# A change to a kernel

A Trainium2 kernel in raw Bass. Each change is traced through the code before it is run; then its result is given, and at the end why.

## The inputs

From the reference program:

~~~python
kernel_name = 'mk_macaron_d1_jaxref_r8_ca2da3'
_drawn_inputs = setup_inputs
def setup_inputs(seed: int=0):
    np.random.seed(seed)
    _w = jnp.asarray
    def _L0_attn_setup():
        import jax, jax.numpy as jnp
        import numpy as np
        HEADS = 16
        def _split_heads(t, h):
            b, y, hd = t.shape
            d = hd // h
            return t.reshape(b, y, h, d).transpose(0, 2, 1, 3).reshape(b * h, y, d)
        def _merge_heads(t, b, h):
            bh, y, d = t.shape
            return t.reshape(b, h, y, d).transpose(0, 2, 1, 3).reshape(b, y, h * d)
        key = jax.random.key(seed)
        ks = jax.random.split(key, 5)
        B, S, D = (8, 512, 128)
        scale = 1.0 / np.sqrt(D)
        x = jax.random.normal(ks[0], (B, S, D), dtype=jnp.float32)
        Wq = jax.random.normal(ks[1], (D, D), dtype=jnp.float32) * scale
        Wk = jax.random.normal(ks[2], (D, D), dtype=jnp.float32) * scale
        Wv = jax.random.normal(ks[3], (D, D), dtype=jnp.float32) * scale
        Wo = jax.random.normal(ks[4], (D, D), dtype=jnp.float32) * scale
        return {'x': x, 'Wq': Wq, 'Wk': Wk, 'Wv': Wv, 'Wo': Wo}
    _L0_attn_in = _L0_attn_setup()
    def _L0_ffn_setup():
        import jax, jax.numpy as jnp
        import numpy as np
        B, S, DIM = (4, 256, 128)
        E, K, HID = (8, 2, 512)
        key = jax.random.key(seed)
        ks = jax.random.split(key, 8)
        init = lambda k, sh: jax.random.normal(k, sh, jnp.float32) * 0.02
        return {'x': jax.random.normal(ks[0], (B, S, DIM), jnp.float32), 'gate_w': init(ks[1], (DIM, E)), 'gate_b': jnp.zeros((E,), jnp.float32), 'w1': init(ks[2], (E, DIM, HID)), 'b1': jnp.zeros((E, HID), jnp.float32), 'w2': init(ks[3], (E, HID, DIM)), 'b2': jnp.zeros((E, DIM), jnp.float32), 'ws1': init(ks[4], (DIM, HID)), 'bs1': jnp.zeros((HID,), jnp.float32), 'ws2': init(ks[5], (HID, DIM)), 'bs2': jnp.zeros((DIM,), jnp.float32)}
    _L0_ffn_in = _L0_ffn_setup()
    _d = {'L0_attn_x': _L0_attn_in['x'], 'L0_attn_Wq': _L0_attn_in['Wq'], 'L0_attn_Wk': _L0_attn_in['Wk'], 'L0_attn_Wv': _L0_attn_in['Wv'], 'L0_attn_Wo': _L0_attn_in['Wo'], 'L0_ffn_gate_w': _L0_ffn_in['gate_w'], 'L0_ffn_gate_b': _L0_ffn_in['gate_b'], 'L0_ffn_w1': _L0_ffn_in['w1'], 'L0_ffn_b1': _L0_ffn_in['b1'], 'L0_ffn_w2': _L0_ffn_in['w2'], 'L0_ffn_b2': _L0_ffn_in['b2'], 'L0_ffn_ws1': _L0_ffn_in['ws1'], 'L0_ffn_bs1': _L0_ffn_in['bs1'], 'L0_ffn_ws2': _L0_ffn_in['ws2'], 'L0_ffn_bs2': _L0_ffn_in['bs2']}
    _x0 = _d['L0_attn_x']
    _d['L0_attn_x'] = jax.random.normal(jax.random.fold_in(jax.random.key(seed), 1), (32, 256, 128), dtype=_x0.dtype)
    del _x0
    return _d
def setup_inputs(seed=0):
    import zlib
    import numpy as np
    out = dict(_drawn_inputs(seed))
    spreads = {'L0_ffn_gate_b': (0.0, 0.1),
     'L0_ffn_b1': (0.0, 0.416),
     'L0_ffn_b2': (0.0, 0.1),
     'L0_ffn_bs1': (0.0, 0.317),
     'L0_ffn_bs2': (0.0, 0.1)}
    factors = {}
    for name, (base, spread) in spreads.items():
        noise = np.random.default_rng([zlib.crc32(name.encode()), seed]).standard_normal(out[name].shape)
        drawn = base * np.exp(spread * noise) if base else spread * noise
        out[name] = jnp.asarray(drawn.astype(out[name].dtype))
    for name, factor in factors.items():
        out[name] = (out[name] * factor).astype(out[name].dtype)
    return out
~~~

## The kernel

This version passes the check below. Parts that the changes do not touch are left out, as marked.

~~~python
from contextlib import ExitStack
import numpy as np
import concourse.bass as bass
from concourse import mybir
F32 = mybir.dt.float32
BF16 = mybir.dt.bfloat16
I32 = mybir.dt.int32
ALU = mybir.AluOpType
ACT = mybir.ActivationFunctionType
AX = mybir.AxisListType
P = 128
HEAD = 8
# ... lines 13 to 16 left out
TILES = 8
HALF = TILES // 2
SEQS = TILES // 2
CHUNK = TILES * P
BT = 4
BLOCK = BT * P
UT = 2
UNIT = UT * P
UNITS = BT // UT
# ... lines 26 to 35 stand in the diff
    HC = hidden // P
    NX = experts + 1
    SH = experts
    tokens = batch * seq
    groups = 2
    chunks = tokens // CHUNK
    per_group = chunks // groups
    gtok = tokens // groups
    SHARED = gtok // BLOCK
    ROUTED = (2 * gtok - experts) // UNIT + experts
    NB = -(-(SHARED * UNITS + ROUTED) // UNITS)
    NU = NB * UNITS
    ROUTED_AT = NU - ROUTED
    RT = ROUTED
    assert dim == P and seq == 2 * P and HC == 4
    assert NB % RING == 0 and SHARED % RING == 0 and SHARED >= AHEAD
    assert SHARED * UNITS <= ROUTED_AT < (SHARED + 1) * UNITS
    CAP = gtok + UNIT
    DUMMY = experts * CAP
    SROW = DUMMY + UNIT
    NR = SROW + gtok
# ... lines 57 to 63 stand in the diff
    HALF_SCALE = float(0.5 / np.sqrt(HEAD))
    with ExitStack() as ctx:
        def sb(name, shape, dt=F32):
            return ctx.enter_context(nc.sbuf_tensor(name, shape, dt))
        def sem(name):
            return ctx.enter_context(nc.semaphore(name))
        def psum(name, shape, dt=F32):
            return ctx.enter_context(nc.psum_tensor(name, shape, dt))
        xbuf = nc.dram_tensor("slots_in", [4 * NR, W], BF16, kind="Internal").ap()
        ybuf = [nc.dram_tensor(f"slots_out{g}", [NB * BLOCK, P], F32, kind="Internal").ap() for g in range(groups)]
        ytok = nc.dram_tensor("token_out", [UNUSED + RING * BLOCK, P], F32, kind="Internal").ap()
# ... lines 75 to 77 left out
        w2h = sb("w2h", [P, NX, HC * P], BF16)
        w2l = sb("w2l", [P, NX, HC * P], BF16)
        b1row = sb("b1row", [NX * HC, P])
        b1t = sb("b1t", [P, NX * HC])
        b2x = sb("b2x", [3 * 32, P])
        b2m = sb("b2m", [3 * 32, P])
        b2p = sb("b2p", [3 * 32, 3, P], BF16)
        b2rep = sb("b2rep", [3 * 32, BT, P], BF16)
        sel = sb("sel", [3 * 32, NX, P], BF16)
        wst = sb("wst", [P, 2, 2, hidden])
        watt = sb("watt", [P, 4, P])
        wqT = sb("wqT", [P, P])
        wkT = sb("wkT", [P, P])
        woT = sb("woT", [P, P])
# ... lines 92 to 98 stand in the diff
        rev = sb("rev", [P, experts])
        ecap = sb("ecap", [P, experts])
        mhalf = sb("mhalf", [P, TILES])
# ... lines 102 to 108 stand in the diff
        tokid = sb("tokid", [P, 2, TILES])
        xT = sb("xT", [P, RING, 2, BLOCK], BF16)
        g32 = sb("g32", [P, 2, HC, BLOCK])
        gl = sb("gl", [P, 2, HC, BLOCK], BF16)
        yout = sb("yout", [P, RING, BT, P])
        etab = sb("etab", [1, NE], I32)
        rtab = sb("rtab", [1, NE], I32)
        st6 = sb("st6", [P, TILES, 6])
        mv = sb("mv", [P, TILES, 2])
# ... lines 118 to 123 left out
        xhl = sb("xhl", [P, 2, TILES, W], BF16)
# ... lines 125 to 137 left out
        idx = sb("idx", [P, 2, K2], I32)
# ... lines 139 to 142 left out
        gix = sb("gix", [P, chunks, K2], I32)
        gidx = sb("gidx", [P, 2, K2], I32)
# ... lines 145 to 165 left out
        padrow = sb("padrow", [1, experts], I32)
        cnt_i = sb("cnt_i", [P, experts], I32)
        nb_i = sb("nb_i", [P, experts], I32)
        nb = sb("nb", [P, experts])
        cumm = sb("cumm", [1, experts, experts])
        cum = sb("cum", [1, experts])
        le = sb("le", [1, RT, experts])
        le2 = sb("le2", [1, RT, experts])
        en = sb("en", [1, RT])
        cp = sb("cp", [1, RT])
        bi = sb("bi", [1, RT])
# ... lines 177 to 185 stand in the diff
        wload = [sem(f"wload{i}") for i in range(2)]
        w_hi, w_lo = sem("w_hi"), sem("w_lo")
        aload = sem("aload")
        zeroed = sem("zeroed")
        const_ready, pool_order = sem("const_ready"), sem("pool_order")
# ... lines 191 to 197 stand in the diff
        y_stored = [sem(f"y_stored{i}") for i in range(RING)]
        ids_kept, returned = sem("ids_kept"), [sem(f"returned{i}") for i in range(RING)]
        tokens_back = [[sem(f"tokens_back{i}_{ch}") for ch in range(2)] for i in range(2)]
        dve_order = sem("dve_order")
        rstd_ready, xn_ready = sem("rstd_ready"), sem("xn_ready")
        xn_turned, xnT_ready = sem("xn_turned"), sem("xnT_ready")
        split_hi, split_lo = sem("split_hi"), sem("split_lo")
        gate_done, assign_ready, rank_done = sem("gate_done"), sem("assign_ready"), sem("rank_done")
        dlog_ready, edl_ready, idx_ready = sem("dlog_ready"), sem("edl_ready"), sem("idx_ready")
        scattered, shared_stored = [[sem(f"{what}{i}") for i in range(2)] for what in ("scattered", "shared_stored")]
        sums_ready, count_done, table_ready, padded = sem("sums_ready"), sem("count_done"), sem("table_ready"), sem("padded")
        gidx_ready, gathered = sem("gidx_ready"), [[sem(f"gathered{i}_{ch}") for ch in range(2)] for i in range(2)]
        shared_back, combined = [sem(f"shared_back{i}") for i in range(2)], sem("combined")
        gram_done, gram_sb, a_done, a_sb = sem("gram_done"), sem("gram_sb"), sem("a_done"), sem("a_sb")
        scores_done, hd_ready, exp_ready, prob_ready = sem("scores_done"), sem("hd_ready"), sem("exp_ready"), sem("prob_ready")
        ct_done, ct_sb, weff_done, weff_sb = sem("ct_done"), sem("ct_sb"), sem("weff_done"), sem("weff_sb")
        att_done, att_added = sem("att_done"), sem("att_added")
        stored, passed = sem("stored"), sem("passed")
# ... lines 216 to 251 left out
            return (L - 1, per_group - 1) if s == 0 else (L, s - 1)
        def chunk_of(L, s):
            return s + (L % groups) * per_group
        def parity(L, s):
            return (s + 1) % 2 if L == 0 else 0
        def wait_apart(eng, sem, value):
            eng.wait_ge(sem, value)
            eng.sem_inc(passed, 1)
# ... lines 260 to 276 stand in the diff
            return sum(16 * (UNITS if routed(m) else 1) for m in range(n % RING, n + 1, RING))
        def returns(n):
            return 16 + 16 * BT * ((n - STORED) // RING)
        def look_up(eng, table, n, most):
            return nc.values_load(table[0:1, bass.ds(n, 1)], engines=[eng.engine], min_val=0, max_val=most,
                                  skip_runtime_bounds_check_because="the table is built from counts that bound its values")
        def first_buffer(L):
            return (L * per_group) - 2
        def buffer_free(eng, sems, per_stage, L, s):
            if L == 0:
                if s >= 2:
                    eng.wait_ge(sems[parity(L, s)], per_stage + (0 if parity(L, s) else 16))
            else:
                eng.wait_ge(sems[0], s * per_stage + (first_buffer(L) * per_stage + 16))
        block = ctx.enter_context(nc.Block())
        @block.sync
# ... lines 293 to 299 stand in the diff
                             x_v[c]).then_inc(xload[min(c, per_group)], 16)
            def load_expert(n):
                e = SH if n == 0 else n - 1
                if n >= 2:
                    sp.wait_ge(w_lo, 2 * (n - 1))
                sp.dma_start(wst[:, n % 2, 0, :], ws1 if e == SH else w1[e]).then_inc(wload[n % 2], 16)
                sp.dma_start(wst[:, n % 2, 1, :].rearrange("p (j d) -> p j d", j=HC),
                             (ws2 if e == SH else w2[e]).rearrange("(j p) d -> p j d", p=P)).then_inc(wload[n % 2], 16)
            def store_shared(L, s):
                wait_apart(sp, split_lo, s + (L * per_group + 1))
                row = s * CHUNK + ((L * NR) + SROW)
                sp.dma_start(xbuf[bass.ds(row, CHUNK), :].rearrange("(p t) d -> p t d", t=TILES),
                             xhl[:, parity(L, s), :, :]).then_inc(shared_stored[parity(L, s)], 16)
# ... lines 313 to 321 stand in the diff
                        sp.wait_ge(shared_stored[parity(0, c)], 32 + (16 if parity(0, c) == 0 else 0) - (0 if c >= 2 else 16))
# ... lines 323 to 329 stand in the diff
                        sp.wait_ge(scattered[0], 16 * K2 * first_buffer(g + 1) + 16)
# ... lines 331 to 343 stand in the diff
                    row = look_up(sp, padrow, e, 4 * NR - UNIT)
                    sp.dma_start(xbuf[bass.ds(row, UNIT), :].rearrange("(p j) d -> p j d", j=UT), zero[:, :, :])\
                        .then_inc(padded, 16)
                sp.wait_ge(padded, 16 * experts * (L + 1))
            def fetch_shared(L, s):
                par = shared_buffer(L, s)
                if not (L == 5 and s == 1):
                    wait_apart(sp, combined, s + ((L - 2) * per_group + FREE - (1 if L == 5 and s > 1 else 0)))
                sp.dma_start(shared_rows(par), ybuf[L % groups][bass.ds(s * CHUNK, CHUNK), :].rearrange("(p t) d -> p t d", t=TILES))\
                    .then_inc(shared_back[par], 16)
            def fetch_tokens(s):
                for k in range(2):
                    row = k * gtok + s * CHUNK
                    sp.dma_start(yg[:, s % 2, k * TILES:(k + 1) * TILES, :],
                                 ytok[row:row + CHUNK, :].rearrange("(p t) d -> p t d", t=TILES))\
                        .then_inc(tokens_back[s % 2][k], 16)
            def store_chunk(L, s):
                c = chunk_of(L, s)
                wait_apart(sp, combined, s + ((L - 2) * per_group + FREE + 1))
                for b in range(SEQS):
                    src = X[:, bass.ds(c * TILES + 2 * b, 2), :]
                    dst = out[bass.ds(c * SEQS + b, 1)].rearrange("a (p j) d -> (a p) j d", j=2)
                    sp.dma_start(dst, src).then_inc(stored, 16)
            for c in range(per_group):
                load_x(c)
                if c == 0:
# ... lines 370 to 373 left out
                    sp.dma_start(b1row[0:experts * HC, :], b1.rearrange("e (j p) -> (e j) p", p=P)).then_inc(aload, 16)
                    sp.dma_start(b1row[experts * HC:NX * HC, :], bs1.rearrange("(j p) -> j p", p=P)).then_inc(aload, 16)
# ... lines 376 to 384 left out
            for g in range(1, 4):
                sp.dma_start(xbuf[g * NR + DUMMY:g * NR + DUMMY + UNIT, :].rearrange("(p j) d -> p j d", j=UT),
# ... lines 387 to 400 left out
            def chunk_part(L, h):
# ... lines 402 to 408 left out
                if L in (2, 3, 4) and s == 0 and h == 2:
                    for t in range(RING):
                        sp.wait_ge(y_stored[t], 16 * (NB // RING * (L - 1) + 1 + (t < 1)))
# ... lines 412 to 415 left out
            for L in range(1, 5):
                for u in range(NB):
# ... lines 418 to 423 left out
                    if n < STORED and first_routed:
                        store_block(n)
                    if n + AHEAD < TOTAL:
                        load_block(n + AHEAD)
                    if n < STORED and not first_routed:
                        store_block(n)
                    chunk_part(L, 2 * u + 1)
            for t in range(RING):
                sp.wait_ge(returned[t], returns(TOTAL + t))
# ... lines 433 to 442 left out
            for t in range(RING):
                sp.wait_ge(y_stored[t], 16 * (STORED // RING + 1))
            for t in range(RING):
                sp.wait_ge(block_in[t], landed(TOTAL - RING + t))
        @block.gpsimd
        def _(pool):
            pool.memset(zero[:, :, :], 0.0).then_inc(zeroed, 1)
            pool.wait_ge(zeroed, 1)
            pool.iota(row_ids(zero), [[1, UT]], base=UNUSED, channel_multiplier=UT).then_inc(const_ready, 1)
            order = [0]
            def put(inst):
                order[0] += 1
# ... lines 455 to 461 stand in the diff
            put(pool.memset(mask[:, :], 1.0))
            put(pool.memset(tri[:, :, :], 1.0))
            put(pool.memset(asum[:, :], 0.0))
            put(pool.memset(sel[:, :, :], 0.0))
            put(pool.iota(rev[:, :], [[-1, experts]], base=experts, channel_multiplier=0, allow_small_or_imprecise_dtypes=True))
            put(pool.iota(ecap[:, :], [[CAP, experts]], base=0, channel_multiplier=0, allow_small_or_imprecise_dtypes=True))
            put(pool.iota(nidx[:, :], [[1, RT]], base=0, channel_multiplier=0, allow_small_or_imprecise_dtypes=True))
            put(pool.iota(tokid[:, :, :], [[gtok, 2], [1, TILES]], base=0, channel_multiplier=TILES,
                          allow_small_or_imprecise_dtypes=True))
# ... lines 471 to 479 stand in the diff
                                   pattern=[[1, experts], [-1, experts]], channel_multiplier=0))
            mk = mask[:, :].rearrange("p (k i) -> p k i", i=HEAD)
            put(pool.affine_select(out=mk, in_=mk, compare_op=ALU.is_ge, fill=0.0, base=0,
                                   pattern=[[-HEAD, P // HEAD], [0, HEAD]], channel_multiplier=1))
            for r in range(0, 3 * 32, 32):
                pool.wait_ge(pool_order, order[0])
                put(pool.affine_select(out=sel[:, :, :], in_=sel[:, :, :], compare_op=ALU.not_equal, fill=1.0, base=-r,
                                       pattern=[[-1, NX], [0, P]], channel_multiplier=1))
            pool.wait_ge(pool_order, order[0])
            pool.affine_select(out=mk, in_=mk, compare_op=ALU.is_ge, fill=0.0, base=HEAD - 1,
                               pattern=[[HEAD, P // HEAD], [0, HEAD]], channel_multiplier=-1).then_inc(const_ready, 1)
            pool.dma_start(xbuf[DUMMY:DUMMY + UNIT, :].rearrange("(p j) d -> p j d", j=UT), zero[:, :, :]).then_inc(scattered[0], 16)
            pool.sem_inc(combined, FREE)
            def scatter(r, par, rows=range(K2), both=False):
                if rows[0] == 0:
                    pool.wait_ge(split_lo, r + 1)
                    wait_apart(pool, idx_ready, r + 1)
                for a in rows:
                    pool.indirect_dma_start(xbuf[:, :], bass.IndirectOffsetOnAxis(idx[:, par, a:a + 1], 0),
                                            xhl[:, a // TILES if both else par, a % TILES, :], None)\
                        .then_inc(scattered[par], 16)
            def gather(L, s, par=0, rows=range(K2)):
                k = s + (L - 2) * per_group
                c = chunk_of(L, s)
                if rows[0] == 0:
                    if par == 0:
                        pool.wait_ge(combined, k + FREE)
                    pool.tensor_copy(gidx[:, par, :], gix[:, bass.ds(c, 1), :].rearrange("p a k -> p (a k)"))\
# ... lines 508 to 510 left out
                for a in rows:
                    pool.indirect_dma_start(yg[:, par, a, :], None, ybuf[L % groups][:, :],
                                            bass.IndirectOffsetOnAxis(gidx[:, par, a:a + 1], 0))\
# ... lines 514 to 520 left out
            def outputs_stored(L):
                pool.wait_ge(table_ready, L - 1)
                for t in range(RING):
                    pool.wait_ge(y_stored[t], 16 * (NB // RING * (L - 1) + 1))
# ... lines 525 to 533 left out
            def return_block(n):
                wait_apart(pool, ids_kept, n - STORED + 1)
                wait_apart(pool, y_ready, n + (1 + FREE))
                for j in range(BT):
                    pool.indirect_dma_start(ytok[:, :], bass.IndirectOffsetOnAxis(oid[:, n % (2 * RING), j:j + 1], 0),
                                            yout[:, n % RING, j, :], None).then_inc(returned[n % RING], 16)
# ... lines 540 to 544 left out
            first_back = STORED + 3
            for n in range(STORED, TOTAL):
                return_block(n)
                if n >= first_back:
                    done, due = ((n - first_back + i) * between // (TOTAL - first_back - 4) for i in range(2))
                    for a in range(min(done, between), min(due, between)):
                        gather(4, 1 + a // K2, 0, range(a % K2, a % K2 + 1))
            for t in range(RING):
                pool.wait_ge(returned[t], returns(TOTAL + t))
            pool.wait_ge(scattered[0], 16 + 16 * K2 * first_buffer(4))
        @block.tensor
        def _(pe):
            pe.wait_ge(aload, 128)
            pe.wait_ge(const_ready, 2)
            for n, m in enumerate((0, 1, 3)):
                pe.transpose(c0[:, n, :], watt[:, m, :], idf[:, :])
            pe.transpose(c0[:, 3, 0:NX * HC], b1row[:, :], idf[0:NX * HC, 0:NX * HC]).then_inc(wT_ready, 1)
            pe.wait_ge(wT_sb, 4)
            def turn_half(n, h, bank=None):
                pe.wait_ge(xn_ready, n + 1)
                if h == 1 and bank is None:
                    pe.wait_ge(xnT_ready, n * 2 + 1)
                for t in range(HALF):
                    last = pe.transpose((bank or c0)[:, t, :], xn[:, h * HALF + t, :], idf[:, :])
                last.then_inc(xn_turned, 1)
# ... lines 570 to 572 left out
            def gate(n, r):
                pe.wait_ge(xnT_ready, n * 2 + 2)
                for t in range(TILES):
                    last = pe.matmul(c1[:, 0, t * experts:(t + 1) * experts], xnT[:, t * P:(t + 1) * P], gw[:, :],
                                     start=True, stop=True)
                last.then_inc(gate_done, 1)
            def rank(r):
# ... lines 580 to 583 left out
                for t in range(1, TILES):
                    last = pe.matmul(o[:, t:, :], onesb[:, :], assign[:, 0:TILES - t, :], start=False, stop=t == TILES - 1)
                last.then_inc(rank_done, 1)
# ... lines 587 to 589 left out
            def att_gram(n, t):
                pe.wait_ge(xn_ready, n + 1)
                for b in range(SEQS):
                    for j in range(2):
                        v = xn[:, 2 * b + j, :]
                        last = pe.matmul(c1[:, b, :], v, v, start=j == 0, stop=j == 1)
                last.then_inc(gram_done, 1)
            def att_product(ready, t, lhsT, rhs, done):
                pe.wait_ge(ready, t + 1)
                for b in range(SEQS):
                    last = pe.matmul(c1[:, b, :], lhsT[:, b, :], rhs, start=True, stop=True)
                last.then_inc(done, 1)
            def att_out(n, t):
                pe.wait_ge(weff_sb, t + 1)
                pe.wait_ge(xnT_ready, n * 2 + 2)
                for h, bank in enumerate((c0, c1)):
                    for a in range(HALF):
                        tile = h * HALF + a
# ... lines 608 to 620 stand in the diff
                return [look_up(pe, etab, n * UNITS + h, SH) for h in range(UNITS)]
            def at_expert(weights, e, cols):
                return weights[:, bass.ds(e, 1), cols].rearrange("p a d -> p (a d)")
# ... lines 624 to 635 stand in the diff
                        pe.matmul(bank[:, own], at_expert(w1h, e, cols), xT[:, slot, 1, own], start=False, stop=False)
                        last = pe.matmul(bank[:, own], at_expert(w1l, e, cols), xT[:, slot, 0, own], start=False, stop=True)
                    last.then_inc(up_done, 1)
            def down(n, es):
                g = n % 2
                bank = yps[g]
                tiles = BT // len(es)
                pe.wait_ge(y_ready, n + (FREE - 1))
                for h, e in enumerate(es):
                    own = slice(h * tiles, (h + 1) * tiles)
                    pe.matmul(bank[:, own, :].rearrange("p t d -> p (t d)"), at_expert(sel, e, slice(0, P)),
                              b2rep[:, own, :].rearrange("p t d -> p (t d)"), start=h == 0, stop=False)
                for j in range(HC):
                    if j % (HC // 2) == 0:
                        pe.wait_ge(lo_done, n * 2 + (1 + j // (HC // 2)))
                    cols = slice(j * P, (j + 1) * P)
                    for t in range(BT):
                        e = es[t // tiles]
                        gh = top_half(g32[:, g, j, t * P:(t + 1) * P])
                        pe.matmul(bank[:, t, :], gh, at_expert(w2h, e, cols), start=False, stop=False)
                        pe.matmul(bank[:, t, :], gh, at_expert(w2l, e, cols), start=False, stop=False)
                        last = pe.matmul(bank[:, t, :], gl[:, g, j, t * P:(t + 1) * P], at_expert(w2h, e, cols), start=False,
                                         stop=j == HC - 1 and t == BT - 1)
                last.then_inc(down_done, 1)
            pe.sem_inc(down_done, FREE)
            for s in range(per_group - 1):
# ... lines 662 to 668 stand in the diff
                    down(0, [SH])
                rank(s)
# ... lines 671 to 678 stand in the diff
                n0 = norm_count(L, s, 0)
                n1 = norm_count(L, s, 1)
                t_ = s + (L - 2) * per_group
                Lt, st = tail_of(L, s)
                n_last = norm_count(0, per_group - 1, 1)
                at = plan(L, s)
                if at.get("last_turn") == h:
                    turn_both(n_last)
# ... lines 687 to 710 left out
                if at.get("gate") == h:
                    gate(n1, s + L * per_group)
            experts_of = {n: [SH] for n in range(SHARED)}
            for n in range(TOTAL):
                L, u = n // NB + 1, n % NB
                if u == SHARED - 2:
                    pe.wait_ge(table_ready, L)
                    if L == 1:
# ... lines 719 to 726 stand in the diff
                if n + 1 < TOTAL:
                    down(n + 1, experts_of[n + 1])
                chunk_part(L, 2 * u + 1)
        @block.scalar
        def _(act):
            act.wait_ge(wT_ready, 1)
            for n, m in enumerate((wqT, wkT, woT)):
                act.activation(m[:, :], c0[:, n, :], ACT.Copy).then_inc(wT_sb, 1)
            act.activation(b1t[:, :], c0[:, 3, 0:NX * HC], ACT.Copy).then_inc(wT_sb, 1)
            def weights_high(n):
                e = SH if n == 0 else n - 1
                act.wait_ge(wload[n % 2], 32 * (n // 2 + 1))
                act.activation(w1h[:, e, :], wst[:, n % 2, 0, :], ACT.Copy).then_inc(w_hi, 1)
                act.activation(w2h[:, e, :], wst[:, n % 2, 1, :], ACT.Copy).then_inc(w_hi, 1)
            def split_high(L, s):
# ... lines 742 to 744 left out
                for k in copies(L, s):
                    last = act.activation(xhl[:, k, :, 0:P], xn[:, :, :], ACT.Copy)
                last.then_inc(split_hi, 1)
            def take_xnT(n, h, bank=None):
                act.wait_ge(xn_turned, n * 2 + (h + 2))
                act.activation(xnT[:, h * HALF * P:(h + 1) * HALF * P], (bank or c0)[:, :, :].rearrange("p t d -> p (t d)"), ACT.Copy)\
                    .then_inc(xnT_ready, 1)
            def take(done, t, dst, kept):
                act.wait_ge(done, t + 1)
                act.activation(dst[:, :, :], c1[:, :, :], ACT.Copy).then_inc(kept, 1)
            def gate_tanh(r):
                act.wait_ge(dlog_ready, r + 1)
                act.activation(edl[:, :], dlog[:, :], ACT.Tanh, scale=0.5).then_inc(edl_ready, 1)
            def head_tanh(t):
# ... lines 759 to 765 stand in the diff
                    if j == 0:
# ... lines 767 to 779 stand in the diff
                    act.wait_ge(y_stored[n % RING], 16 * (n // RING + 1))
                else:
                    act.wait_ge(y_stored[n % RING], 16 * (STORED // RING + 1))
                    act.wait_ge(returned[n % RING], returns(n))
                act.activation(yout[:, n % RING, :, :], yps[n % 2][:, :, :], ACT.Copy).then_inc(y_ready, 1)
# ... lines 785 to 791 stand in the diff
                take_xnT(norm_count(0, s, 1), 1, c1)
                for n in batch(s):
# ... lines 794 to 804 stand in the diff
                    gate_tanh(s)
            take_y(0)
            def chunk_part(L, h):
                s, h = chunk_at(L, h)
                n0 = norm_count(L, s, 0)
                n1 = norm_count(L, s, 1)
                t_ = s + (L - 2) * per_group
                Lt, st = tail_of(L, s)
# ... lines 813 to 837 left out
                if at.get("weff") == h:
                    take(weff_done, t_, weff, weff_sb)
                if at.get("turn1") == h:
                    take_xnT(n1, 0)
                    take_xnT(n1, 1, c1)
                if at.get("split") == h:
                    split_high(L, s)
            for n in range(TOTAL):
# ... lines 846 to 853 stand in the diff
                    else:
                        gelus(n + 2, [SH])
                chunk_part(L, 2 * u)
                if n + 1 < TOTAL:
                    take_y(n + 1)
                chunk_part(L, 2 * u + 1)
        @block.vector
        def _(dve):
            class Order:
                n = 0
            def step(inst):
                Order.n += 1
                inst.then_inc(dve_order, 1)
# ... lines 867 to 873 left out
            def split_bias():
# ... lines 875 to 883 left out
                for k in range(3):
                    rows = slice(32 * k, 32 * k + 32)
                    dve.tensor_copy(b2rep[rows, :, :], b2p[rows, k, :].unsqueeze(1).to_broadcast([32, BT, P])).then_inc(b2_ready, 1)
            def tile_of(c, t):
                return X[:, bass.ds(c * TILES + t, 1), :].rearrange("p a d -> p (a d)")
            def stats(c, n):
# ... lines 890 to 897 left out
                step(dve.tensor_scalar(rstd[:, :].bitcast(I32), ve[:, :].bitcast(I32), -0.5, float(ROOT_SEED), ALU.mult, ALU.add))
                step(dve.tensor_scalar(half_var[:, :], ve[:, :], -0.5, None, ALU.mult))
                for k in range(ROOT_ROUNDS):
# ... lines 901 to 905 left out
                    last = dve.scalar_tensor_tensor(rstd[:, :], sq[:, :], 1.5, rstd[:, :], ALU.add, ALU.mult)
                    if k < ROOT_ROUNDS - 1:
                        step(last)
                last.then_inc(rstd_ready, 1)
            def normalise(c, n):
                dve.wait_ge(rstd_ready, n + 1)
                dve.wait_ge(xn_turned, n * 2 + 1)
                for t in range(TILES):
                    last = dve.tensor_scalar(xn[:, t, :], tile_of(c, t),
                                             mv[:, t, 0:1], rstd[:, t:t + 1], ALU.subtract, ALU.mult)
                last.then_inc(xn_ready, 1)
            def split_low(L, s):
                dve.wait_ge(split_hi, s + (L * per_group + 1))
                if L == LAST:
                    for k in copies(L, s):
                        step(dve.tensor_scalar(row_ids(xhl[:, k, :, :]), tokid[:, k, :], 0.0, None, ALU.add))
                    settle()
                    step(dve.tensor_scalar(tokid[:, :, :], tokid[:, :, :], float(CHUNK), None, ALU.add))
                for k in copies(L, s):
                    last = dve.tensor_tensor(xhl[:, k, :, P:2 * P], xn[:, :, :], xhl[:, k, :, 0:P], ALU.subtract)
                last.then_inc(split_lo, 1)
# ... lines 927 to 960 left out
            def slots(L, s):
# ... lines 962 to 966 left out
                here = pos[:, bass.ds(s, 1), :]
# ... lines 968 to 971 left out
            def weights(L, s):
                c = chunk_of(L, s)
                dve.wait_ge(edl_ready, s + (L * per_group + 1))
                step(dve.tensor_scalar(wts[:, 0, bass.ds(c * TILES, TILES)], edl[:, :], -0.25, 0.25, ALU.mult, ALU.add))
                step(dve.tensor_scalar(wts[:, 1, bass.ds(c * TILES, TILES)], edl[:, :], 0.25, 0.25, ALU.mult, ALU.add))
            def table(L):
                def bc(ap, n):
                    return ap.unsqueeze(1).to_broadcast([ap.shape[0], n, experts])
                rows = slice(L * NU + ROUTED_AT, L * NU + ROUTED_AT + RT)
# ... lines 981 to 984 left out
                step(dve.tensor_scalar(cnt_i[:, :], cnt[:, :], float(UNIT - 1), None, ALU.add))
# ... lines 986 to 988 left out
                step(dve.tensor_scalar(nb_i[:, :], cnt_i[:, :], UNIT.bit_length() - 1, None, ALU.arith_shift_right))
# ... lines 990 to 1003 left out
                step(dve.tensor_scalar(ok[:, :], en[:, :], float(experts), float(UNIT), ALU.is_lt, ALU.mult))
# ... lines 1005 to 1009 left out
                step(dve.tensor_copy(etab[:, rows], en[:, :]))
                settle()
                step(dve.tensor_tensor(rtab[:, rows], ro[:, :], bo[:, :], ALU.add))
                step(dve.memset(hop[:, 0:1], float(ROUTED_AT * UNIT)))
                step(dve.tensor_scalar(hop[:, 1:experts], nb[:, 0:experts - 1], float(UNIT), -float(CAP), ALU.mult, ALU.add))
# ... lines 1015 to 1022 left out
                g = L % groups
# ... lines 1024 to 1028 left out
            def combine_choice(L, s, ch, par=0):
# ... lines 1030 to 1037 left out
                for t in range(TILES):
                    xc = tile_of(c, t)
                    step(dve.scalar_tensor_tensor(xc, yg[:, par, ch * TILES + t, :], wts[:, ch, bass.ds(c * TILES + t, 1)],
                                                  xc, ALU.mult, ALU.add))
            def combine_shared(L, s):
# ... lines 1043 to 1049 left out
                xa = X[:, bass.ds(chunk_of(L, s) * TILES, TILES), :]
                dve.scalar_tensor_tensor(xa, shared_rows(par), 0.5, xa, ALU.mult, ALU.add).then_inc(combined, 1)
                wait_apart(dve, combined, k + (1 + FREE))
# ... lines 1053 to 1062 left out
            def att_soft2(t):
# ... lines 1064 to 1076 left out
                for b in range(SEQS):
                    last = dve.tensor_tensor(prob[:, b, :].rearrange("p (k i) -> p k i", i=HEAD),
                                             mask[:, :].rearrange("p (k i) -> p k i", i=HEAD),
                                             hp[:, b, :].unsqueeze(1).to_broadcast([P, P // HEAD, HEAD]), ALU.mult)
                last.then_inc(prob_ready, 1)
            def att_add(L, s, t):
                c = chunk_of(L, s)
                for h, bank in enumerate((c0, c1)):
                    dve.wait_ge(att_done, t * 2 + (h + 1))
                    xa = X[:, bass.ds(c * TILES + h * HALF, HALF), :]
# ... lines 1087 to 1095 stand in the diff
                    step(dve.tensor_scalar(idhop[:, n % 2, own], idf32[:, n % 2, own], float(UNUSED),
                                           float(n % RING * BLOCK + h * UNIT), ALU.is_ge, ALU.mult))
                settle()
                dve.tensor_tensor(oid[:, n % (2 * RING), :], idhop[:, n % 2, :], idf32[:, n % 2, :], ALU.add).then_inc(ids_kept, 1)
            def split_block(n):
                g = n % 2
                for j in range(0, HC, 2):
                    dve.wait_ge(gelu_done, n * HC + (j + 2 + FREE))
                    dve.tensor_tensor(gl[:, g, j:j + 2, :], g32[:, g, j:j + 2, :], top_halves(g32[:, g, j:j + 2, :]), ALU.subtract)\
                        .then_inc(lo_done, 1)
            dve.memset(b2x[:, :], 0.0).then_inc(b2_zeroed, 1)
            dve.wait_ge(const_ready, 2)
            dve.wait_ge(xload[0], 16)
            for k in range(2):
                dve.tensor_scalar(row_ids(xhl[:, k, :, :]), tokid[:, k, :], 0.0, None, ALU.add)
            stats(0, norm_count(0, 0, 1))
            for s in range(per_group - 1):
                n1 = norm_count(0, s, 1)
                normalise(s, n1)
                split_low(0, s)
                if s == 2:
                    split_block(0)
                if s > 0:
# ... lines 1119 to 1185 left out
            for n in range(TOTAL):
                L, u = n // NB + 1, n % NB
                if STORED <= n + 3 < TOTAL:
                    keep_ids(n + 3)
                chunk_part(L, 2 * u)
                if n + 2 < TOTAL:
# ... lines 1192 to 1215 left out
~~~

## The check

Each version is built for the chip and then run in the instruction-level simulator with its race detector on. The run must end, and the outputs must be finite and agree with the reference within bounds. A version can fail by a data race, a semaphore race, a deadlock, NaN or inf, wrong values, a read of memory that it has not written, or a refusal by the build. The simulator fills memory that was never written with NaN and refuses most reads of bytes that still belong to an earlier tile.

## Change 1, to the kernel above

~~~diff
--- before.py
+++ after.py
@@ -26,10 +26,6 @@
 RING = 4
 AHEAD = 5
 FREE = 12
-HBANK = [0, 1, 2, 0, 1, 2, 0, 1, 2, 0, 1, 2, 0, 1, 2, 1]
-def back(pattern, at):
-    n = len(pattern)
-    return next(d for d in range(1, n + 1) if pattern[(at - d) % n] == pattern[at % n])
 def macaron_block(nc, x, wq, wk, wv, wo, gate_w, gate_b, w1, b1, w2, b2, ws1, bs1, ws2, bs2, out):
     batch, seq, dim = x.shape
     experts, _, hidden = w1.shape
@@ -57,7 +53,7 @@
     NE = 4 * NU
     TOTAL = 4 * NB
     K2 = 2 * TILES
-    W = 2 * P + 2
+    W = 2 * P + 16
     LAST = 3
     UNUSED = 2 * gtok
     STORED = LAST * NB + SHARED
@@ -92,7 +88,6 @@
         gw = sb("gw", [P, experts])
         gb = sb("gb", [P, experts])
         idf = sb("idf", [P, P])
-        idb = sb("idb", [P, P], BF16)
         onesb = sb("onesb", [P, P], BF16)
         upper = sb("upper", [P, P], BF16)
         mask = sb("mask", [P, P])
@@ -102,7 +97,7 @@
         tri = sb("tri", [1, experts, experts])
         nidx = sb("nidx", [1, RT])
         zero = sb("zero", [P, UT, W], BF16)
-        xin = sb("xin", [P, RING, BT, W], BF16)
+        idin = sb("idin", [P, 2 * RING, BT, 2], BF16)
         oid = sb("oid", [P, 2 * RING, BT], I32)
         idf32 = sb("idf32", [P, 2, BT])
         idhop = sb("idhop", [P, 2, BT])
@@ -177,9 +172,8 @@
         ok = sb("ok", [1, RT])
         bo = sb("bo", [1, RT])
         ro = sb("ro", [1, RT])
-        hps = [psum(f"hps{i}", [P, BLOCK]) for i in range(3)]
+        hps = [psum(f"hps{i}", [P, BLOCK]) for i in range(HC)]
         yps = [psum(f"yps{i}", [P, BT, P]) for i in range(2)]
-        tps = psum("tps", [P, 2, BT, P], BF16)
         c0 = psum("c0", [P, HALF, P])
         c1 = psum("c1", [P, SEQS, P])
         xload = [sem(f"xload{i}") for i in range(per_group + 1)]
@@ -191,7 +185,7 @@
         wT_ready, wT_sb = sem("wT_ready"), sem("wT_sb")
         zero_ready = sem("zero_ready")
         block_in = [sem(f"block_in{i}") for i in range(RING)]
-        turned, xT_ready = sem("turned"), sem("xT_ready")
+        ids_in = [sem(f"ids_in{i}") for i in range(2 * RING)]
         up_done, gelu_done = sem("up_done"), sem("gelu_done")
         lo_done, down_done, y_ready = sem("lo_done"), sem("down_done"), sem("y_ready")
         b2_zeroed, b2_loaded, b2_order, b2_ready = sem("b2_zeroed"), sem("b2_loaded"), sem("b2_order"), sem("b2_ready")
@@ -260,17 +254,15 @@
         def copies(L, s):
             return (0, 1) if L == LAST else (parity(L, s),)
         def row_ids(rows):
-            return rows[:, :, 2 * P:W].bitcast(I32)[:, :, 0]
+            return rows[:, :, 2 * P:2 * P + 2].bitcast(I32)[:, :, 0]
         def top_half(values):
             return values.bitcast(BF16).rearrange("p (n h) -> p n h", h=2)[:, :, 1]
         def top_halves(values):
             return values.bitcast(BF16).rearrange("p j (n h) -> p j n h", h=2)[:, :, :, 1]
         def batch(s):
             return range(2 * s, 2 * s + 2)
-        def by_unit(rows):
-            return rows.rearrange("(h p j) d -> p h j d", h=UNITS, j=UT)
-        def in_units(tile):
-            return tile.rearrange("p (h j) d -> p h j d", h=UNITS)
+        def by_tile(rows):
+            return rows.rearrange("(t p) d -> p t d", p=P)
         def routed(n):
             return n % NB >= SHARED
         def landed(n):
@@ -293,7 +285,6 @@
         def _(sp):
             for t in range(RING):
                 sp.sem_inc(y_stored[t], 16)
-            sp.sem_inc(turned, FREE)
             sp.sem_inc(shared_stored[0], 16)
             def load_x(c):
                 sp.dma_start(X[:, c * TILES:(c + 1) * TILES, :].rearrange("p (b j) d -> p b j d", b=SEQS),
@@ -313,9 +304,7 @@
             def load_block(n):
                 slot, g, m = n % RING, n // NB, n % NB
                 if n >= RING:
-                    wait_apart(sp, turned, n + (FREE - RING + 1))
-                if n - RING >= STORED:
-                    wait_apart(sp, ids_kept, n - RING - STORED + 1)
+                    wait_apart(sp, up_done, HC * (n - RING + 1))
                 if not routed(n):
                     c = m // (SHARED // per_group)
                     if g == 0:
@@ -323,7 +312,7 @@
                     else:
                         sp.wait_ge(shared_stored[0], 16 * (first_buffer(g) + c + 2))
                     row = g * NR + SROW + m * BLOCK
-                    sp.dma_start(in_units(xin[:, slot, :, :]), by_unit(xbuf[row:row + BLOCK, :])).then_inc(block_in[slot], 16)
+                    sp.dma_start_transpose(xT[:, slot, :, :], xbuf[row:row + BLOCK, 0:2 * P]).then_inc(block_in[slot], 16)
                 else:
                     if m == SHARED:
                         pad_slots(g)
@@ -331,13 +320,18 @@
                         sp.wait_ge(scattered[1], 2 * 16 * K2)
                     for h in range(UNITS):
                         row = look_up(sp, rtab, g * NU + m * UNITS + h, 4 * NR - UNIT)
-                        sp.dma_start(xin[:, slot, h * UT:(h + 1) * UT, :],
-                                     xbuf[bass.ds(row, UNIT), :].rearrange("(p j) d -> p j d", j=UT)).then_inc(block_in[slot], 16)
+                        sp.dma_start_transpose(xT[:, slot, :, h * UNIT:(h + 1) * UNIT], xbuf[bass.ds(row, UNIT), 0:2 * P])\
+                            .then_inc(block_in[slot], 16)
+                        if n >= STORED:
+                            if h == 0 and n >= STORED + 2 * RING:
+                                sp.wait_ge(ids_kept, n - 2 * RING - STORED + 1)
+                            sp.dma_start(idin[:, n % (2 * RING), h * UT:(h + 1) * UT, :],
+                                         by_tile(xbuf[bass.ds(row, UNIT), 2 * P:2 * P + 2])).then_inc(ids_in[n % (2 * RING)], 16)
             def store_block(n):
                 g, m = n // NB, n % NB
                 wait_apart(sp, y_ready, n + (1 + FREE))
-                sp.dma_start(by_unit(ybuf[g % groups][m * BLOCK:(m + 1) * BLOCK, :]),
-                             in_units(yout[:, n % RING, :, :])).then_inc(y_stored[n % RING], 16)
+                sp.dma_start(by_tile(ybuf[g % groups][m * BLOCK:(m + 1) * BLOCK, :]), yout[:, n % RING, :, :])\
+                    .then_inc(y_stored[n % RING], 16)
             def pad_slots(L):
                 sp.wait_ge(table_ready, L + 1)
                 for e in range(experts):
@@ -455,7 +449,6 @@
                 inst.then_inc(pool_order, 1)
             put(pool.memset(mhalf[:, :], -0.5))
             put(pool.memset(idf[:, :], 0.0))
-            put(pool.memset(idb[:, :], 0.0))
             put(pool.memset(etab[:, :], SH))
             put(pool.memset(onesb[:, :], 1.0))
             put(pool.memset(upper[:, :], 0.0))
@@ -471,9 +464,8 @@
             pool.wait_ge(pool_order, order[0])
             for g in range(4):
                 put(pool.memset(rtab[:, g * NU:(g + 1) * NU], g * NR + DUMMY))
-            for m in (idf, idb):
-                put(pool.affine_select(out=m[:, :], in_=m[:, :], compare_op=ALU.not_equal, fill=1.0, base=0,
-                                       pattern=[[-1, P]], channel_multiplier=1))
+            put(pool.affine_select(out=idf[:, :], in_=idf[:, :], compare_op=ALU.not_equal, fill=1.0, base=0,
+                                   pattern=[[-1, P]], channel_multiplier=1))
             put(pool.affine_select(out=upper[:, :], in_=upper[:, :], compare_op=ALU.is_ge, fill=1.0, base=0,
                                    pattern=[[-1, P]], channel_multiplier=1))
             put(pool.affine_select(out=tri[:, :, :], in_=tri[:, :, :], compare_op=ALU.is_ge, fill=0.0, base=0,
@@ -608,13 +600,6 @@
                         last = pe.matmul(bank[:, a, :], xnT[:, tile * P:(tile + 1) * P], weff[:, tile // 2, :],
                                          start=True, stop=True)
                     last.then_inc(att_done, 1)
-            def turn_block(n):
-                pe.wait_ge(block_in[n % RING], landed(n))
-                pe.wait_ge(xT_ready, n + FREE)
-                for h in range(2):
-                    for j in range(BT):
-                        last = pe.transpose(tps[:, h, j, :], xin[:, n % RING, j, h * P:(h + 1) * P], idb[:, :])
-                last.then_inc(turned, 1)
             def expert_of(n):
                 if not routed(n):
                     return [SH]
@@ -624,12 +609,11 @@
             def up(n, es):
                 slot = n % RING
                 span = BLOCK // len(es)
-                pe.wait_ge(xT_ready, n + FREE + 1)
+                pe.wait_ge(block_in[slot], landed(n))
                 for j in range(HC):
-                    at = HC * slot + j
-                    bank = hps[HBANK[at]]
+                    bank = hps[j]
                     cols = slice(j * P, (j + 1) * P)
-                    pe.wait_ge(gelu_done, n * HC + (j + 1 - back(HBANK, at) + FREE))
+                    pe.wait_ge(gelu_done, n * HC + (j + 1 - HC + FREE))
                     for h, e in enumerate(es):
                         own = slice(h * span, (h + 1) * span)
                         pe.matmul(bank[:, own], at_expert(w1h, e, cols), xT[:, slot, 0, own], start=True, stop=False)
@@ -662,7 +646,6 @@
                 n1 = norm_count(0, s, 1)
                 turn_both(n1)
                 if s == 2:
-                    turn_block(2)
                     up(1, [SH])
                 gate(n1, s)
                 if s == 2:
@@ -671,8 +654,6 @@
                 if s == 1:
                     pe.wait_ge(w_lo, 2)
                     pe.wait_ge(b2_ready, 3)
-                    turn_block(0)
-                    turn_block(1)
                     up(0, [SH])
             def chunk_part(L, h):
                 s, h = chunk_at(L, h)
@@ -719,8 +700,6 @@
                         pe.wait_ge(w_lo, 2 * NX)
                 if n + 2 < TOTAL:
                     experts_of[n + 2] = expert_of(n + 2)
-                if n + 3 < TOTAL:
-                    turn_block(n + 3)
                 if n + 2 < TOTAL:
                     up(n + 2, experts_of[n + 2])
                 chunk_part(L, 2 * u)
@@ -759,7 +738,6 @@
                 act.wait_ge(hd_ready, t + 1)
                 act.activation(hth[:, :, :], hd2[:, :, :], ACT.Tanh, scale=HALF_SCALE).then_inc(exp_ready, 1)
             def gelus(n, es):
-                slot = n % RING
                 span = BLOCK // len(es)
                 for j in range(HC):
                     act.wait_ge(up_done, n * HC + (j + 1))
@@ -767,13 +745,9 @@
                         act.wait_ge(down_done, n + (FREE - 1))
                     for h, e in enumerate(es):
                         own = slice(h * span, (h + 1) * span)
-                        last = act.activation(g32[:, n % 2, j, own], hps[HBANK[HC * slot + j]][:, own], ACT.Gelu,
+                        last = act.activation(g32[:, n % 2, j, own], hps[j][:, own], ACT.Gelu,
                                               bias=b1t[:, bass.ds(e * HC + j, 1)])
                     last.then_inc(gelu_done, 1)
-            def take_xT(n):
-                act.wait_ge(turned, n + (1 + FREE))
-                act.activation(xT[:, n % RING, :, :].rearrange("p h s -> p (h s)"),
-                               tps[:, :, :, :].rearrange("p h a b -> p (h a b)"), ACT.Copy).then_inc(xT_ready, 1)
             def take_y(n):
                 act.wait_ge(down_done, n + (1 + FREE))
                 if n < STORED:
@@ -785,7 +759,6 @@
             act.sem_inc(xn_turned, 1)
             act.sem_inc(gelu_done, FREE)
             act.sem_inc(y_ready, FREE)
-            act.sem_inc(xT_ready, FREE)
             for s in range(per_group - 1):
                 split_high(0, s)
                 take_xnT(norm_count(0, s, 1), 0)
@@ -794,11 +767,6 @@
                     weights_high(n)
                 if s < 2:
                     gate_tanh(s)
-                if s == 1:
-                    take_xT(0)
-                    take_xT(1)
-                if s == 2:
-                    take_xT(2)
                 if s >= 1:
                     gelus(s - 1, [SH])
                 if s == 2:
@@ -846,8 +814,6 @@
                 L, u = n // NB + 1, n % NB
                 if u == SHARED - 2:
                     act.wait_ge(table_ready, L)
-                if n + 3 < TOTAL:
-                    take_xT(n + 3)
                 if n + 2 < TOTAL:
                     if routed(n + 2):
                         gelus(n + 2, [look_up(act, etab, (n + 2) * UNITS + h, SH) for h in range(UNITS)])
@@ -1087,9 +1053,9 @@
                     dve.tensor_tensor(xa, bank[:, :, :], xa, ALU.add).then_inc(att_added, 1)
                 wait_apart(dve, att_added, t * 2 + 2)
             def keep_ids(n):
-                dve.wait_ge(turned, n + (1 + FREE))
+                dve.wait_ge(ids_in[n % (2 * RING)], 16 * UNITS * ((n - STORED) // (2 * RING) + 1))
                 wait_apart(dve, y_ready, n + (FREE - 3))
-                step(dve.tensor_copy(idf32[:, n % 2, :], row_ids(xin[:, n % RING, :, :])))
+                step(dve.tensor_copy(idf32[:, n % 2, :], idin[:, n % (2 * RING), :, :].bitcast(I32)[:, :, 0]))
                 settle()
                 for h in range(UNITS):
                     own = slice(h * UT, (h + 1) * UT)
~~~

### Trace

1. Hunks in order.
- Header: `HBANK` and `back` go.
- `W` goes from 258 to 272. It sizes `xbuf`, `zero` and `xhl`.
- `idb` and `xin` go. `idin` [P, 8, BT, 2] arrives.
- PSUM: `hps` has four tensors, `tps` goes.
- Semaphores: `turned` and `xT_ready` go, `ids_in[8]` arrives.
- Helpers: `row_ids` is cut to columns 256:258. `by_tile` replaces `by_unit` and `in_units`.
- SP: `load_block` transposes by DMA into `xT`, waits on `up_done`, and loads ids into `idin`. `store_block` uses `by_tile`.
- Pool: the `idb` setup goes.
- PE: `turn_block` goes; `up` waits on `block_in` and uses `hps[j]`.
- ACT: `take_xT` goes; `gelus` reads `hps[j]`.
- DVE: `keep_ids` reads `idin`.

2. Constants. tokens = 32*256 = 8192, gtok = 4096, CHUNK = 1024, chunks = 8, per_group = 4, SHARED = 8. ROUTED = 8184//256 + 8 = 39. NB = ceil(55/2) = 28, NU = 56, ROUTED_AT = 17, TOTAL = 112, STORED = 92.

3. PSUM banks. `hps` is 4 x 2 KiB, `yps` 2, `c0` and `c1` one each: eight banks, the whole PSUM. Before it was 3+2+1+2, also eight. It fits.

4. `hps` reuse. `up(n)` for bank j waits `gelu_done >= n*4 + j + 1 - 4 + 12`. For n=0, j=0 that is 9, j=3 is 12; the preset FREE = 12 meets both. For n=1, j=0 it is 13, the gelu of block 0, j=0, the last reader of bank 0. For n=111, j=3 it is 456 = 12 + 444, which is block 110's j=3 gelu. Each bank is freed by its exact reader.

5. `xT` slot reuse. `load_block(n)` for n >= 4 waits `up_done >= 4*(n-3)`. n=4 needs 4, all of `up(0)`; n=111 needs 432, through block 107. The increment sits on the last matmul of each j, and PE matmuls complete in program order. Every reader of the slot is therefore finished before the overwrite.

6. Can SP stall? In steady state iteration n issues `load_block(n + AHEAD)`, needing `up(n+1)`, which PE issues in iteration n-1 or the prologue. Block 4 needs `up(0)`, printed at s == 1. Block 4 belongs to chunk 4//2 = 2, split later than that. The exact SP prologue position is in left-out lines 387 to 400, so the ordering there is not confirmed, but no printed cycle appears.

7. `block_in` counts. A shared block adds 16 once; a routed block adds 16 twice. `landed` sums 16 or 32 per visit of the slot, matching. Increments for block n follow `up_done` of n-4, which waited for `landed(n-4)`, so two visits never mix.

8. `ids_in` counts. Slot n % 8 gets two loads of 16 = 32 per visit. For n=92 the wait is 32*1, for n=100 it is 64, for n=108 it is 96. Refill at n=100 first waits `ids_kept >= 1`, met by `keep_ids(92)`. DVE issues that at iteration 89, while SP reaches block 100 at iteration 95. No deadlock, and no mixing.

9. Row order. The transpose puts row s at column s of `xT`. `down` takes `t*P:(t+1)*P`, so partition p of `yout[:, slot, t]` is row t*128 + p. `by_tile` stores "(t p) d -> p t d", the same map. `idin` uses `by_tile` over 256 rows with h*UT, giving row h*256 + t*128 + p. Ids and outputs agree. `bitcast(I32)` of [P, 4, 2] bf16 gives [P, 4, 1], and index 0 is legal.

10. Legality of the DMA transpose. The Trainium skill's DMA page asks for HWDGE, an SBUF destination, a 2-byte dtype, a partition count that is a multiple of 16 and 32-byte SBUF alignment. SP issues it, `xT` is in SBUF, bf16, 512 or 256 rows. Destination offsets are multiples of 512 bytes. A row of 272 bf16 is 544 bytes = 17*32. Folding 256 output rows into `[P, 2, ...]` is not covered by that page. All printed transposes are on SP, so the page's warning about two transposing streams does not apply.

11. Filler rows. Unit 16 of each group reads `DUMMY`, filled from `zero`. `pool.memset(zero[:, :, :], 0.0)` covers all 272 columns, and the iota then writes the ids. These rows are fully written.

12. Who writes the widened `xhl` rows? `split_high` writes columns `0:P`. `split_low` writes `P:2 * P`. `row_ids(xhl[:, k, :, :])` now writes only `2 * P:2 * P + 2`, both in the DVE prologue and at L == LAST. The union is columns 0 to 257. Columns 258 to 271, 28 bytes per row, have no printed writer. The printed Pool prologue memsets `zero`, `mhalf`, `idf`, `etab`, `onesb`, `upper`, `mask`, `tri`, `asum`, `sel` and `rtab`, not `xhl`.

13. Who reads those columns? `store_shared` sends `xhl[:, parity(L, s), :, :]`, all 272 columns. For L=0, s=0 the parity is 1, after `split_lo` reaches 1: each partition sends 8 rows, each with 14 unwritten elements. `scatter` sends `xhl[:, ..., a % TILES, :]`, again the full width. Both read SBUF that was never written.

14. Is the read harmless? Downstream the transposes take `0:2 * P` and the id loads take `2 * P:2 * P + 2`, so NaN in the padding would never reach a matmul. The read itself still occurs in the source DMA. The earlier kernel covered its whole W = 258 before the first store, by the prologue loop `for k in range(2)` that writes ids although no block before STORED uses them. With W = 272 that loop no longer covers the row. Left-out lines could hold an `xhl` memset, but none is printed.

15. Space. `xin` (8256 bytes) and `idb` (256) leave; `xhl` grows 448, `zero` 56, `idin` takes 128. The total shrinks.

16. Weighing. Counts, banks, row maps and slot reuse close. The one open fault is the 28-byte tail of each `xhl` row, met on every schedule at the first `store_shared` or `scatter` of L = 0. The forecast is a read of never-written memory there. The remaining doubts are a left-out memset, a simulator that tolerates the DMA copying NaN padding that no one consumes, and a build refusal of the folded transpose.

Verdict before the run: it reads memory that it has not written, or goes out of bounds (chance of passing: 27 in 100).

### Result

The version read memory that it had not written, or went out of bounds.

~~~text
RuntimeError: Attempt to read data for sbuf tensor xhl (id: 54) accessed memory that's partially uninitialized
~~~

## Trying a fix

Steps 12 and 13 found it: the tensor `xhl` that the message calls partially uninitialized has columns 258 to 271 unwritten since `W = 2 * P + 16`. A repair must write them in both buffers before `split_lo`; the DVE id loop already sits there.

~~~diff
--- before.py
+++ after.py
@@ -1074,4 +1074,5 @@
             dve.wait_ge(xload[0], 16)
             for k in range(2):
+                dve.memset(xhl[:, k, :, 2 * P + 2:W], 0.0)
                 dve.tensor_scalar(row_ids(xhl[:, k, :, :]), tokid[:, k, :], 0.0, None, ALU.add)
             stats(0, norm_count(0, 0, 1))
~~~

The memsets write columns 258 to 271 of both buffers before DVE reaches any `split_low`, so `store_shared` and `scatter`, which wait on `split_lo`, read full rows. They touch no other writer's columns and change no count or space. No printed later writer needs to repeat them. The remaining risk is a second fault that the first hid, above all in the folded DMA transpose or its ordering, none of which has been reached; passing is still more likely than not. Chance of passing: 72 in 100.

The patched version passed the check.

The run confirms that writing the tails lets the whole change pass the simulator's check; the patched version was not run on a chip. The patch cures the read, adds no wait and gives up no part of the change. "A repair must write them" is too strong: by the printed readers, both DMAs could instead send only `0:2 * P + 2`, which no run tested. No run tested one hunk alone.

## Why change 1 failed

The check's rule decides the case: a DMA may not read memory that was never written, even where no later reader uses the bytes. In the passing kernel `row_ids` reached `W`, so the prologue's ids and the two splits together wrote the whole row before a DMA read it.

On a chip the stray bytes would only be copied: the transposes take `0:2 * P` and the id loads `2 * P:2 * P + 2`. By the printed code only the checker objects; not run there.

The trace in hindsight. The forecast was right, and by the real cause; steps 12 and 13 decided it.

Step 15 holds on a recount: 2 copies x 8 tiles x 14 elements x 2 bytes is 448 bytes per partition, and the total shrinks by 7880 bytes per partition.

Steps 6 and 14 leaned on left-out lines, the SP prologue and a possible `xhl` memset. The message settles the second: no left-out line had written all of what the refused read took in. It names the tensor but neither the reader nor the columns; those come from the printed code, and the pass with only the tails written bears them out. The pass of the patched version settles, for the simulator and the order that it ran, the SP prologue and the folded transpose that steps 6 and 10 left open.

To carry over. When a row is widened, list the column ranges that each writer covers before each read, and compare their union with the range that the read takes, even where later readers skip the padding.
